# A change to a kernel

A Trainium2 kernel in Tile for eight cores. Each change is traced through the code before it is run; then its result is given, and at the end why.

## The inputs

From the reference program:

~~~python
kernel_name = 'mk_prb_d1_jaxref_r4_b1caac'
_drawn_inputs = setup_float32
def setup_float32(seed: int=0):
    np.random.seed(seed)
    _w = jnp.asarray
    def _L0_attn_setup():
        import jax, jax.numpy as jnp
        import numpy as np
        H = 16
        G = 16
        R = 4
        WIN = 64
        NEG = -1000000000.0
        key = jax.random.key(0)
        ks = jax.random.split(key, 9)
        dm, D = (256, 256 // H)
        s = 0.02
        return {'x': jax.random.normal(ks[0], (1, 512, dm), dtype=jnp.float32), 'Wq': jax.random.normal(ks[1], (dm, dm), dtype=jnp.float32) * s, 'Wk': jax.random.normal(ks[2], (dm, dm), dtype=jnp.float32) * s, 'Wv': jax.random.normal(ks[3], (dm, dm), dtype=jnp.float32) * s, 'Wo': jax.random.normal(ks[4], (dm, dm), dtype=jnp.float32) * s, 'Wck': jax.random.normal(ks[5], (G * D, D), dtype=jnp.float32) * s, 'Wcv': jax.random.normal(ks[6], (G * D, D), dtype=jnp.float32) * s, 'Wg': jax.random.normal(ks[7], (D, 3), dtype=jnp.float32) * s, 'bg': jnp.zeros((3,), dtype=jnp.float32)}
    _L0_attn_in = _L0_attn_setup()
    def _L0_ffn_setup():
        import jax, jax.numpy as jnp
        import numpy as np
        E = 8
        K = 2
        CAP_FACTOR = 1.0
        key = jax.random.key(0)
        k0, k1, k2, k3 = jax.random.split(key, 4)
        B, S, M, H = (4, 512, 256, 1024)
        x = jax.random.normal(k0, (B, S, M), jnp.float32)
        wg = jax.random.normal(k1, (M, E), jnp.float32) * 0.02
        w1 = jax.random.normal(k2, (E, M, H), jnp.float32) * 0.02
        b1 = jnp.zeros((E, H), jnp.float32)
        w2 = jax.random.normal(k3, (E, H, M), jnp.float32) * 0.02
        b2 = jnp.zeros((E, M), jnp.float32)
        return {'x': x, 'wg': wg, 'w1': w1, 'b1': b1, 'w2': w2, 'b2': b2}
    _L0_ffn_in = _L0_ffn_setup()
    _d = {'L0_attn_x': _L0_attn_in['x'], 'L0_attn_Wq': _L0_attn_in['Wq'], 'L0_attn_Wk': _L0_attn_in['Wk'], 'L0_attn_Wv': _L0_attn_in['Wv'], 'L0_attn_Wo': _L0_attn_in['Wo'], 'L0_attn_Wck': _L0_attn_in['Wck'], 'L0_attn_Wcv': _L0_attn_in['Wcv'], 'L0_attn_Wg': _L0_attn_in['Wg'], 'L0_attn_bg': _L0_attn_in['bg'], 'L0_ffn_wg': _L0_ffn_in['wg'], 'L0_ffn_w1': _L0_ffn_in['w1'], 'L0_ffn_b1': _L0_ffn_in['b1'], 'L0_ffn_w2': _L0_ffn_in['w2'], 'L0_ffn_b2': _L0_ffn_in['b2']}
    _x0 = _d['L0_attn_x']
    _d['L0_attn_x'] = jax.random.normal(jax.random.fold_in(jax.random.key(0), 1), (4, 2048, 256), dtype=_x0.dtype)
    del _x0
    return _d
def setup_float32(seed=0):
    import zlib
    import numpy as np
    out = dict(_drawn_inputs(seed))
    spreads = {'L0_attn_bg': (0.0, 0.8), 'L0_ffn_b1': (0.0, 0.8), 'L0_ffn_b2': (0.0, 0.53)}
    factors = {'L0_attn_Wq': 8.0,
     'L0_attn_Wk': 8.0,
     'L0_attn_Wv': 6.656,
     'L0_attn_Wo': 6.631,
     'L0_attn_Wck': 8.0,
     'L0_attn_Wcv': 8.0,
     'L0_attn_Wg': 8.0,
     'L0_ffn_w1': 3.087}
    for name, (base, spread) in spreads.items():
        noise = np.random.default_rng([zlib.crc32(name.encode()), seed]).standard_normal(out[name].shape)
        drawn = base * np.exp(spread * noise) if base else spread * noise
        out[name] = jnp.asarray(drawn.astype(out[name].dtype))
    for name, factor in factors.items():
        out[name] = (out[name] * factor).astype(out[name].dtype)
    return out
def setup_inputs():
    return {k: jnp.asarray(v).astype(jnp.bfloat16) for k, v in setup_float32(0).items()}
~~~

## The kernel

This version passes the check below. Parts that the changes do not touch are left out, as marked.

~~~python
import contextlib
import numpy as np
import ml_dtypes
import concourse.bass as bass
from concourse import mybir
from concourse.kernels.custom_comms import mesh as cc_mesh
F32 = mybir.dt.float32
BF = mybir.dt.bfloat16
U32 = mybir.dt.uint32
I32 = mybir.dt.int32
AF = mybir.ActivationFunctionType
OP = mybir.AluOpType
AX = mybir.AxisListType
T, DM, NH, G, NB = 2048, 256, 16, 16, 128
NT, NJ = 16, 4
NEG = -1.0e9
BIG = 1.0e9
NTOK, NTT = 1024, 8
NE, HID, NS = 8, 1024, 24
CAP = 2048.0
OVER = 300
WB = 2
VW = 288
CQ, CWG, CW3, CK, CV, NW = 0, 256, 264, 272, 528, 784
def input_shard_spec():
    return {"L0_attn_x": (("core_a", "core_b"), None, None)}
def _consts():
# ... lines 28 to 51 left out
    bf["iota"] = np.tile(np.arange(128)[None, :], (128, 1))
    bf["pidx"] = np.tile(p[:, None], (1, 24))
    bf["tidx"] = np.tile(np.repeat(np.arange(8), 2)[None, :], (128, 1))
    bf["m128"] = np.tile(128.0 * np.arange(24)[None, :], (128, 1))
    bf["lt8"] = np.tile((np.arange(8)[:, None] > np.arange(8)[None, :]).reshape(1, 64), (128, 1))
    bf["eye8"] = np.tile(np.eye(8).reshape(1, 64), (128, 1))
# ... lines 58 to 61 left out
    return bf
def _consts_h(hh):
    bf = {}
    p = np.arange(128)
    t = 128 * hh + p
    b = np.arange(16)
    bf["cdiag"] = np.where(t[:, None] < 16 * (b[None, :] + 1), NEG, 0.0)
# ... lines 69 to 71 left out
    bf["z0"] = (t >= 16)[:, None]
    bf["caus"] = np.where((p[:, None] > p[None, :]) & (hh == 0), -BIG, 0.0)
    bf["hv"] = np.full((128, 1), float(hh))
    q = np.arange(512)
    tq = 256 * (q // 128) + 128 * hh + q % 128
    cm0 = np.zeros((128, 512))
    cm1 = np.zeros((128, 512))
# ... lines 79 to 86 left out
def _pack(bf):
    offs, cols = {}, 0
    for k, a in bf.items():
        offs[k] = (cols, a.shape[1])
        cols += a.shape[1]
    blob = np.zeros((128, cols), dtype=ml_dtypes.bfloat16)
    for k, a in bf.items():
        blob[:, offs[k][0] : offs[k][0] + offs[k][1]] = np.asarray(a, dtype=np.float32).astype(ml_dtypes.bfloat16)
    return blob, offs, cols
def _order_weights():
    w = np.zeros((64, 8 * 8), dtype=ml_dtypes.bfloat16)
    for c in range(8):
        for m in range(8):
            key = (c // 2, 2 * m + c % 2)
            for r in range(8):
                for m2 in range(8):
                    w[r * 8 + m2, c * 8 + m] = (r // 2, 2 * m2 + r % 2) < key
    return w
def kernel(tc, ins, outs):
    nc = tc.nc
    V, S, PE, PO, SY = nc.vector, nc.scalar, nc.tensor, nc.gpsimd, nc.sync
# ... lines 108 to 115 left out
    with contextlib.ExitStack() as es:
        cp = es.enter_context(tc.sbuf_pool(name="const", bufs=1))
        wp = es.enter_context(tc.sbuf_pool(name="work", bufs=2))
# ... lines 119 to 122 left out
        dr = es.enter_context(tc.tile_pool(name="dram", bufs=1, space=bass.MemoryType.DRAM))
        sp = es.enter_context(tc.sbuf_pool(name="setup", bufs=1))
        pid = SY.partition_id()
        hh = pid % 2
        xo = cp.tile([128, NTT, DM], BF, name="xo")
        xv = x_d[0].rearrange("(m u p) d -> u p m d", u=2, p=128)
        xs = {}
        def load_x(j, eng):
            xs[j] = sp.tile([128, 4, DM], BF, name="xs", tag="xs", bufs=2)
            eng.dma_start(out=xs[j][:], in_=x_d[0, 512 * j : 512 * (j + 1), :].rearrange("(n p) d -> p n d", p=128))
        load_x(0, S)
        SY.dma_start(out=xo[:], in_=xv[bass.ds(hh, 1)].rearrange("u p m d -> p (u m) d"))
        wall = sp.tile([128, 2, NW], BF, name="wall", tag="a4", bufs=1)
        S.dma_start(out=wall[:, :, CK : CK + 256], in_=ins["L0_attn_Wk"][:, :].rearrange("(k p) c -> p k c", p=128))
        cb = cp.tile([128, ncol], BF, name="cb")
        PO.dma_start(out=cb[:], in_=blob_d[:, :])
        def C(k):
            o, n = offs[k]
            return cb[:, o : o + n]
        load_x(1, SY)
        S.dma_start(out=wall[:, :, CQ : CQ + 256], in_=ins["L0_attn_Wq"][:, :].rearrange("(k p) c -> p k c", p=128))
        SY.dma_start(out=wall[:, :, CV : CV + 256], in_=ins["L0_attn_Wv"][:, :].rearrange("(k p) c -> p k c", p=128))
        S.dma_start(out=wall[:, :, CWG : CWG + 8], in_=ins["L0_ffn_wg"][:, :].rearrange("(k p) c -> p k c", p=128))
        chb = cp.tile([128, nch], BF, name="chb")
        SY.dma_start(out=chb[:], in_=blobh_d[:, bass.ds(hh * nch, nch)])
        def CH(k):
            o, n = offh[k]
            return chb[:, o : o + n]
        wct = sp.tile([16, 2, 16, 16], BF, name="wct")
        for i, nm in enumerate(("L0_attn_Wck", "L0_attn_Wcv")):
            PO.dma_start(out=wct[:, i], in_=ins[nm][:, :].rearrange("(g d) c -> d g c", d=16))
        wgt = cp.tile([16, 3], BF, name="wgt")
        PO.dma_start(out=wgt[:], in_=ins["L0_attn_Wg"][:, :])
        bg = cp.tile([1, 3], BF, name="bg")
        PO.dma_start(out=bg[:], in_=ins["L0_attn_bg"][:].unsqueeze(0))
        wo = cp.tile([128, 2, 256], BF, name="wo")
        S.dma_start(out=wo[:], in_=ins["L0_attn_Wo"][:, :].rearrange("(k p) c -> p k c", p=128))
        b1s = cp.tile([8, HID], BF, name="b1s")
        b2s = cp.tile([8, DM], BF, name="b2s")
        PO.dma_start(out=b1s[:], in_=ins["L0_ffn_b1"][:, :])
        PO.dma_start(out=b2s[:], in_=ins["L0_ffn_b2"][:, :])
        oww = cp.tile([64, 8], BF, name="oww")
        SY.dma_start(out=oww[:], in_=ow_d[:, bass.ds(pid * 8, 8)])
        ident = C("ident")
        mbd = C("mbd")
        ka = cp.tile([128, 4, 128 + T], BF, name="ka")
        vA = cp.tile([128, NT + 1, VW], BF, name="vA")
        vcA = cp.tile([128, VW], BF, name="vcA")
        kcbd = cp.tile([128, 4, 4, NB], BF, name="kcbd")
        qtm = cp.tile([128, NTT, NH, 16], BF, name="qtm")
        lgt = cp.tile([128, NTT, 11], F32, name="lgt")
        gtb = cp.tile([128, 3, NTT], F32, name="gtb")
        cmb = [cp.tile([128, 4, 128], BF, name=f"cmb{u}") for u in range(2)]
        rmx = cp.tile([128, 8], F32, name="rmx")
        om = [cp.tile([128, 4, 256], BF, name=f"om{u}") for u in range(2)]
        z0f = cp.tile([128, 2], F32, name="z0f")
        epsc = cp.tile([128, 1], F32, name="epsc")
        V.memset(epsc[:], 1e-5)
        PO.memset(vA[:, 0, :], 0.0)
        PO.memset(vA[:, 1:, 272:VW], 0.0)
        PO.memset(vA[:, 1:, 0:272].rearrange("p a (h e) -> p a h e", e=17)[:, :, :, 16:17], 1.0)
        PO.memset(vcA[:], 0.0)
        PO.memset(vcA[:, 0:272].rearrange("p (h e) -> p h e", e=17)[:, :, 16:17], 1.0)
        PO.memset(ka[:, :, 0:128], 0.0)
        mv = sp.tile([128, NT, 2], F32, name="mv")
        rs = sp.tile([128, NT], F32, name="rs")
        rsb = sp.tile([128, 2, NT], BF, name="rsb")
        mvo = cp.tile([128, NTT, 2], F32, name="mvo")
        rso = cp.tile([128, NTT], F32, name="rso")
        xT = {}
        def stats(src, dst, i):
            st = wp.tile([128, 6], F32, name="st", tag="st", bufs=4)
            V.bn_stats(st[:], src)
            V.bn_aggr(dst[:, i, :], st[:])
        def transpose4(src, key, ev=None):
            dst = xT[key] = sp.tile([128, 2, 512], BF, name="xT", tag="xT", bufs=3)
            tp = ps_m.tile([128, 2, 512], BF, name="tp", tag="m")
            for i in range(4):
                for k in range(2):
                    PE.transpose(tp[:, k, 128 * i : 128 * i + 128], src[:, i, 128 * k : 128 * k + 128], ident)
            if ev is None:
                S.activation(dst[:], tp[:], AF.Copy)
            else:
                V.tensor_copy(dst[:], tp[:])
        def rstd(dst, src, sl):
            S.activation(dst[:, sl], src[:, sl, 1], AF.Sqrt, bias=epsc[:])
            V.reciprocal(dst[:, sl], dst[:, sl])
        def xstat(j):
            if j >= 2:
                load_x(j, SY)
            for i in range(4):
                stats(xs[j][:, i, :], mv, 4 * j + i)
            sl = slice(4 * j, 4 * j + 4)
            rstd(rs, mv, sl)
            V.tensor_copy(rsb[:, 0, sl], rs[:, sl])
            V.tensor_tensor(rsb[:, 1, sl], rs[:, sl], rsb[:, 0, sl], OP.subtract)
            dm = wp.tile([128, 2, 2], F32, name="dm", tag="dm", bufs=2)
            dr_ = wp.tile([128, 2], F32, name="dr_", tag="dr_", bufs=2)
            mvv = mv[:, sl, :].rearrange("p (m u) c -> p u m c", u=2)
            rsv = rs[:, sl].rearrange("p (m u) -> p u m", u=2)
            osl = slice(2 * j, 2 * j + 2)
            V.tensor_tensor(dr_[:], rsv[:, 1], rsv[:, 0], OP.subtract)
            V.scalar_tensor_tensor(rso[:, osl], dr_[:], z0f[:, 1:2], rsv[:, 0], OP.mult, OP.add)
            V.tensor_tensor(dm[:], mvv[:, 1], mvv[:, 0], OP.subtract)
            V.scalar_tensor_tensor(mvo[:, osl, :], dm[:], z0f[:, 1:2], mvv[:, 0], OP.mult, OP.add)
        V.tensor_copy(z0f[:, 0:1], CH("z0"))
        V.tensor_copy(z0f[:, 1:2], CH("hv"))
        whl = [sp.tile([128, 2, n], BF, name=f"whl{u}") for u, n in enumerate((NW, CV))]
        def centre(c0, n):
            pwm = ps_m.tile([128, 512], F32, name="pwm", tag="m")
            for k in range(2):
                PE.matmul(pwm[:, 0:n], C("mean"), wall[:, k, c0 : c0 + n], start=(k == 0), stop=(k == 1))
            wcen = sp.tile([128, 2, 512], F32, name="wcen", tag="kkB", bufs=1)
            V.tensor_tensor(wcen[:, :, 0:n], wall[:, :, c0 : c0 + n],
                            pwm[:, 0:n].unsqueeze(1).to_broadcast([128, 2, n]), OP.subtract)
            V.tensor_copy(whl[0][:, :, c0 : c0 + n], wcen[:, :, 0:n])
            nl = 256 if c0 == CK else n
            PO.tensor_tensor(whl[1][:, :, c0 : c0 + nl], wcen[:, :, 0:nl], whl[0][:, :, c0 : c0 + nl], OP.subtract)
# ... lines 241 to 245 left out
        wav = sp.tile([128, 2, 16], F32, name="wav")
        wavb = sp.tile([128, 2, 16], BF, name="wavb")
        wavT = sp.tile([16, 256], BF, name="wavT")
        V.tensor_reduce(wav[:], wall[:, :, CQ : CQ + 256].rearrange("p k (h d) -> p k d h", d=16), AX.X, OP.add)
        V.tensor_scalar(wavb[:], wav[:], 1.0 / 16.0, None, OP.mult)
        tpw = ps_m.tile([128, 1024], BF, name="tpw", tag="m")
# ... lines 252 to 254 left out
        pw3 = ps_m.tile([128, 512], F32, name="pw3", tag="m")
# ... lines 256 to 261 left out
        bdk = sp.tile([128, 16, 8, 16], BF, name="bdk")
        bdv = sp.tile([128, 16, 8, 16], BF, name="bdv", tag="a4", bufs=1)
        pwc = ps_m.tile([128, 2, 256], F32, name="pwc", tag="m")
        for i in range(2):
            PE.matmul(pwc[:, i, :], C("rep")[0:16, :], wct[:, i].rearrange("p g c -> p (g c)"), start=True, stop=True)
        wc8 = sp.tile([128, 2, 16, 16], BF, name="wc8")
        S.activation(wc8[:].rearrange("p i g c -> p i (g c)"), pwc[:], AF.Copy)
        mbf = sp.tile([128, 2, 8], F32, name="mbf")
# ... lines 270 to 276 left out
        zlf = cp.tile([128, 2], F32, name="zlf")
        V.tensor_copy(zlf[:], C("zlo"))
        kmx = cp.tile([8, NJ], F32, name="kmx")
        qmx = cp.tile([128, 2], F32, name="qmx")
        kq = cp.tile([128, 2, 2], BF, name="kq")
        V.memset(kq[:], 0.0)
        shift = cp.tile([128, 2], F32, name="shift")
        def qproj(m):
            pq = ps_m.tile([128, 512], F32, name="pq", tag="m")
            ops = [(u, k) for u in range(2) for k in range(2)]
            for ix, (u, k) in enumerate(ops):
                PE.matmul(pq[:, 0:267], xT[f"o{m // 4}"][:, k, 128 * (m % 4) : 128 * (m % 4) + 128], whl[u][:, k, 0:267],
                          start=(ix == 0), stop=(ix == 3))
            V.tensor_scalar(qtm[:, m].rearrange("p h d -> p (h d)"), pq[:, 0:256], rso[:, m : m + 1], None, OP.mult)
            V.tensor_scalar(lgt[:, m, :], pq[:, 256:267], rso[:, m : m + 1], None, OP.mult)
        def qbound(g, late_=False):
            sq = sp.tile([128, 4, NH, 16], BF, name="sqq", tag="s2", bufs=2)
            src = qtm[:, 4 * g : 4 * g + 4]
            if late_:
                PO.tensor_tensor(sq[:], src, src, OP.mult)
            else:
                S.activation(sq[:], src, AF.Square)
            q2 = sp.tile([128, 64], F32, name="q2n", tag="q2n", bufs=1)
            V.tensor_reduce(q2[:], sq[:].rearrange("p i h d -> p (i h) d"), AX.X, OP.add)
            V.tensor_reduce(qmx[:, g : g + 1], q2[:], AX.X, OP.max)
        def kshift(g):
            V.tensor_copy(kq[:, g, 0:1], qmx[:, g : g + 1])
            kmm = cp.tile([8, 1], F32, name=f"kmm{g}")
            V.tensor_reduce(kmm[:], kmx[:, 0 : 2 * g + 2], AX.X, OP.max)
            V.tensor_copy(kq[0:8, g, 1:2], kmm[:])
            tk = ps_m.tile([128, 1024], BF, name="tk", tag="m")
            for u in range(2):
                PE.transpose(tk[0:1, 128 * u : 128 * u + 128], kq[:, g, u : u + 1], ident)
            mm2 = cp.tile([1, 2], F32, name=f"mm2{g}")
            V.tensor_reduce(mm2[:], tk[0:1, 0:256].rearrange("p (a b) -> p a b", a=2), AX.X, OP.max)
            ms = cp.tile([1, 1], F32, name=f"ms{g}")
            V.tensor_tensor(ms[:], mm2[:, 0:1], mm2[:, 1:2], OP.add)
            V.tensor_scalar(ms[:], ms[:], 0.125 * 1.03, -70.0, OP.mult, OP.add)
            msb = cp.tile([1, 1], BF, name=f"msb{g}")
            V.tensor_scalar(msb[:], ms[:], 1.01, 0.0, OP.mult, OP.max)
            psh = ps_m.tile([128, 512], F32, name="psh", tag="m")
            PE.matmul(psh[:, 0:1], C("ones")[0:1, :], msb[:], start=True, stop=True)
            V.tensor_scalar(shift[:, g : g + 1], psh[:, 0:1], -1.0, None, OP.mult)
        kTt, klt, vTt = {}, {}, {}
        def kprep(j, late_):
            pr_ = ps_m.tile([128, 512], F32, name="prr", tag="m")
            for i in range(4):
                for u in range(2):
                    PE.matmul(pr_[:, 128 * i : 128 * i + 128],
                              rsb[:, u, 4 * j + i : 4 * j + i + 1].to_broadcast([128, 128]), ident,
                              start=(u == 0), stop=(u == 1))
            rb = sp.tile([128, 512], F32, name="rb", tag="rb", bufs=2)
            if late_:
                V.tensor_copy(rb[:], pr_[:])
            else:
                S.activation(rb[:], pr_[:], AF.Copy)
            yield 600, 0
            H = j // 2
            if j % 2 == 0:
                if H == 0:
                    kTt[H] = wp.tile([128, 2, 2, 1024], BF, name="kkA", tag="cq", bufs=1)
                else:
                    kTt[H] = sp.tile([128, 2, 2, 1024], BF, name="kkB", tag="kkB", bufs=1)
                vTt[H] = sp.tile([128, 2, 1024], BF, name=f"vT{H}", tag=f"vT{H}", bufs=1)
            js = slice(512 * (j % 2), 512 * (j % 2) + 512)
            kT, klo = kTt[H][:, 0, :, js], kTt[H][:, 1, :, js]
            for o in range(2):
                pm = ps_m.tile([128, 512], F32, name="pm", tag="m")
                for ix in range(4):
                    u, k = ix // 2, ix % 2
                    PE.matmul(pm[:], whl[u][:, k, CK + 128 * o : CK + 128 * o + 128], xT[j][:, k, :],
                              start=(ix == 0), stop=(ix == 3))
                kt32 = sp.tile([128, 512], F32, name="kt32", tag="kt", bufs=2)
                V.tensor_tensor(kt32[:], pm[:], rb[:], OP.mult)
                V.tensor_copy(kT[:, o, :], kt32[:])
                PO.tensor_tensor(klo[:, o, :], kt32[:], kT[:, o, :], OP.subtract)
                for h in range(8):
                    hd = 8 * o + h
                    SY.dma_start(
                        out=ka[32 * (hd % 4) : 32 * (hd % 4) + 16, hd // 4, 128 + 512 * j : 640 + 512 * j],
                        in_=kT[16 * h : 16 * h + 16, o, :])
                yield 1100, 1000
            sq = sp.tile([128, 2, 512], BF, name="sqk", tag="s2", bufs=2)
            if late_:
                PO.tensor_tensor(sq[:], kT, kT, OP.mult)
            else:
                S.activation(sq[:], kT, AF.Square)
            yield 0, 3500
            km2 = cp.tile([8, 2], F32, name=f"km2{j}")
            for o in range(2):
                nrm = ps_m.tile([128, 512], F32, name="nrm", tag="m")
                PE.matmul(nrm[0:8, :], mbd, sq[:, o], start=True, stop=True)
                V.tensor_reduce(km2[:, o : o + 1], nrm[0:8, :], AX.X, OP.max)
            V.tensor_reduce(kmx[:, j : j + 1], km2[:], AX.X, OP.max)
            yield 500, 1000
        def onehot(H):
            dst = ka[:, :, 128 + 1024 * H : 1152 + 1024 * H].rearrange("p q (a b) -> p q a b", b=256)
            src = C("epat").unsqueeze(1).unsqueeze(1).to_broadcast([128, 4, 4, 256])
            if H == 0:
                S.activation(dst, src, AF.Copy)
            else:
                V.tensor_copy(dst, src)
        def vprep(j, late_):
            vT = vTt[j // 2][:, :, 512 * (j % 2) : 512 * (j % 2) + 512]
            vtm = sp.tile([128, 4, 256], BF, name="vtm", tag="s2", bufs=2)
            for i2 in range(2):
                pm = ps_m.tile([128, 2, 256], F32, name="pmv", tag="m")
                for i in range(2):
                    tt = 4 * j + 2 * i2 + i
                    for k in range(2):
                        PE.matmul(pm[:, i, :], xT[j][:, k, 128 * (tt % 4) : 128 * (tt % 4) + 128],
                                  whl[0][:, k, CV : CV + 256], start=(k == 0), stop=(k == 1))
                t0 = 4 * j + 2 * i2
                V.tensor_tensor(vtm[:, 2 * i2 : 2 * i2 + 2], pm[:],
                                rs[:, t0 : t0 + 2].unsqueeze(2).to_broadcast([128, 2, 256]), OP.mult)
                PO.tensor_copy(vA[:, 1 + t0 : 3 + t0, 0:272].rearrange("p a (h e) -> p a h e", e=17)[:, :, :, 0:16],
                               vtm[:, 2 * i2 : 2 * i2 + 2].rearrange("p i (h d) -> p i h d", d=16))
                yield 550, 1500
            tp = ps_m.tile([128, 2, 512], BF, name="vtp", tag="m")
            for i in range(4):
                for o in range(2):
                    PE.transpose(tp[:, o, 128 * i : 128 * i + 128], vtm[:, i, 128 * o : 128 * o + 128], ident)
            if late_:
                V.tensor_copy(vT, tp[:])
            else:
                S.activation(vT, tp[:], AF.Copy)
            yield 550, 1500
        def compress(b0_, n, kT, klo, vT):
            bs = slice(b0_, b0_ + n)
            hi = sp.tile([128, 2, 2, n], BF, name="kchi", tag="kchi", bufs=1)
            lo = sp.tile([128, 2, 2, n], BF, name="kclo", tag="kclo", bufs=1)
            for q2_ in range(2):
                pk = [ps_m.tile([128, 512], F32, name="pk", tag="m") for _ in range(2)]
                for g in range(16):
                    for u, src in enumerate((kT, klo)):
                        for hf in range(2):
                            hs = slice(64 * hf, 64 * hf + 64)
                            PE.matmul(pk[hf][:, 0:n], bdk[hs, g].rearrange("p a b -> p (a b)"),
                                      src[hs, q2_, :].rearrange("p (n g) -> p g n", g=16)[:, g, :],
                                      start=(g + u == 0), stop=(g + u == 16), skip_group_check=True)
                for hf in range(2):
                    V.tensor_copy(hi[:, hf, q2_], pk[hf][:, 0:n])
                    V.tensor_tensor(lo[:, hf, q2_], pk[hf][:, 0:n], hi[:, hf, q2_], OP.subtract)
                yield 1100, 600
            V.tensor_scalar(lo[:], lo[:], zlf[:, 1:2], None, OP.mult)
            V.scalar_tensor_tensor(lo[:], hi[:], zlf[:, 0:1], lo[:], OP.mult, OP.add)
            for quad in range(4):
                V.tensor_tensor(kcbd[:, quad, :, bs], lo[:, quad % 2, quad // 2].unsqueeze(1).to_broadcast([128, 4, n]),
                                C("m4").unsqueeze(2).to_broadcast([128, 4, n]), OP.mult)
            pm = ps_m.tile([128, 512], F32, name="pmc", tag="m")
            for o in range(2):
                for g in range(16):
                    PE.matmul(pm[bs, 128 * o : 128 * o + 128],
                              vT[:, o, :].rearrange("p (n g) -> p g n", g=16)[:, g, :],
                              bdv[:, g].rearrange("p a b -> p (a b)"), start=(g == 0), stop=(g == 15))
                yield 1100, 300
            V.tensor_copy(vcA[bs, 0:272].rearrange("p (h e) -> p h e", e=17)[:, :, 0:16],
                          pm[bs, 0:256].rearrange("p (h d) -> p h d", d=16))
        def drain(gen):
            for _ in gen:
                pass
        def masks(g, quad, res):
            np_ = 4 * (g + 1)
            qsrc = qtm[:, 4 * g : 4 * g + 4, 4 * quad : 4 * quad + 4, :]
            qq = wp.tile([128, 4, 4, 32], BF, name="qq", tag="qq", bufs=1)
            for z in range(2):
                PO.tensor_copy(qq[:, :, :, 16 * z : 16 * z + 16], qsrc)
            q2 = wp.tile([128, 512], BF, name="q2", tag="q2", bufs=2)
            tp = ps_m.tile([128, 1024], BF, name="q2p", tag="m")
# ... lines 446 to 449 left out
            cq = wp.tile([128, 4, 8, 4, 32], BF, name="cq", tag="cq", bufs=1)
            for i in range(4):
                n = min(np_, 4 * g + i + 1)
                PO.tensor_copy(cq[:, i, 0:n, :, 0:16], qsrc[:, i].unsqueeze(1).to_broadcast([128, n, 4, 16]))
            cm = cmb[quad % 2]
            for i in range(4):
                m = 4 * g + i
                n = 16 * (m + 1)
                sc = ps_m.tile([128, 4, 128], F32, name="sc", tag="m")
                PE.matmul(sc[:, :, 0:n], q2[:, 128 * i : 128 * i + 128], kcbd[:, quad, :, 0:n],
                          start=True, stop=False, skip_group_check=True)
                PE.matmul(sc[:, :, n - 16 : n], ident, CH("cdiag").unsqueeze(1).to_broadcast([128, 4, 16]),
                          start=False, stop=True, skip_group_check=True)
                mx = wp.tile([128, 4, 8], F32, name="mx", tag="mx", bufs=3)
                for r in range(4):
                    V.max(mx[:, r, :], sc[:, r, 0:n])
                dst = cq[:, i, 0 : m + 1, :, 16:32]
                V.tensor_tensor(dst, sc[:, :, 0:n].rearrange("p r (a b) -> p a r b", b=16),
                                mx[:, :, 3:4].unsqueeze(1).to_broadcast([128, m + 1, 4, 16]), OP.is_lt)
                nd = cm[:, i].rearrange("p (r z) -> p r z", z=32)[:, :, 31]
                if m == 0:
                    fa = CH("fa").unsqueeze(1).to_broadcast([128, 4, 16])
                    fb = CH("fb").unsqueeze(1).to_broadcast([128, 4, 16])
                    V.tensor_tensor(cq[:, 0, 0, :, 16:32], cq[:, 0, 0, :, 16:32], fa, OP.mult)
                    V.tensor_tensor(cq[:, 0, 0, :, 16:32], cq[:, 0, 0, :, 16:32], fb, OP.add)
                    V.tensor_scalar(nd, mx[:, :, 0], -1.0, z0f[:, 0:1], OP.mult, OP.mult)
                else:
                    V.tensor_scalar(nd, mx[:, :, 0], -1.0, None, OP.mult)
                yield 350, (700 if i < 3 else 2000)
            cmt = wp.tile([128, 512], BF, name="cmt", tag="cmt", bufs=2)
            tp = ps_m.tile([128, 1024], BF, name="cmp", tag="m")
# ... lines 481 to 484 left out
            qa = wp.tile([128, 3328], BF, name="qa", tag="qa", bufs=2)
# ... lines 486 to 493 left out
            for a in range(0, len(todo), 8):
                ch = todo[a : a + 8]
                tp = ps_m.tile([128, 1024], BF, name="qap", tag="m")
                for ix, (c, i, P) in enumerate(ch):
                    PE.transpose(tp[:, 128 * ix : 128 * ix + 128], cq[:, i, P].rearrange("p a b -> p (a b)"), ident)
                V.tensor_copy(qa[:, ch[0][0] : ch[0][0] + 128 * len(ch)], tp[:, 0 : 128 * len(ch)])
                yield 70 * len(ch), 800
            res.append((q2, cmt, qa, pos))
        klt2 = {}
        def local_keys(g, quad):
            t = wp.tile([128, 1024], BF, name="kl", tag="kl", bufs=2)
            SY.dma_start(out=t[:], in_=ka[:, quad, bass.ds(hh * 128 + 1024 * g, 1024)])
            klt2[(g, quad)] = t
        vlt = {}
        def local_vals(g):
            t = wp.tile([128, 8, VW], BF, name="vl", tag="vl", bufs=1)
            SY.dma_start(out=t[:], in_=vA[:, bass.ds(hh + 8 * g, 8), :])
            vlt[g] = t
        def jobs(g, quad, ops):
# ... lines 513 to 516 left out
            sh = shift[:, g : g + 1]
            kl, vl = klt2[(g, quad)], vlt[g]
            J = []
            def get(key, pool, name, tag):
                if key not in st:
                    st[key] = pool.tile([128, 512], F32, name=name, tag=tag)
                return st[key]
            def comp(a):
                def sc():
                    t = st["c", a] = ps_s.tile([128, 2, 512], F32, name="sct", tag="s")
                    for w in range(3):
                        for a_ in range(2):
                            r = 2 * a + a_
                            rr = slice(32 * r, 32 * r + 32)
                            if w == 0:
                                l, rh = kcbd[rr, quad, r, 0:nb], q2[rr, :]
                            elif w == 1:
                                s0 = 96 - 64 * g
# ... lines 535 to 539 left out
                def ex():
                    p = st["pc", a] = pp.tile([128, 2, 512], BF, name="pc", tag="pt", bufs=4)
                    S.activation(p[0 : nb - 1], st["c", a][0 : nb - 1], AF.Exp, scale=0.25)
                def post():
                    if a == 0:
                        return
                    oc = ps_m.tile([128, 512], F32, name="oc", tag="m")
                    for r in range(4):
                        h = 4 * quad + r
                        PE.matmul(oc[32 * r : 32 * r + 32, :], vcA[0 : nb - 1, 17 * h : 17 * h + 32],
                                  st["pc", r // 2][0 : nb - 1, r % 2, :], start=True, stop=True, skip_group_check=True)
                    st["ob", 0] = wp.tile([128, 512], BF, name="osb", tag="osb", bufs=4)
                    V.tensor_copy(st["ob", 0][:], oc[:])
                return sc, ex, post, 2, 1000
            def halo(a):
                def sc():
                    t = st["h", a] = ps_s.tile([128, 2, 512], F32, name="slh", tag="s")
                    for i in range(4):
                        for a_ in range(2):
                            r = 2 * a + a_
                            PE.matmul(t[:, a_, 32 * i : 32 * i + 32], kl[32 * r : 32 * r + 16, 256 * i : 256 * i + 128],
                                      q2[32 * r : 32 * r + 16, 128 * i : 128 * i + 32], start=True, stop=True,
                                      skip_group_check=True)
                def ex():
                    if a == 0:
                        st["plh"] = pp.tile([128, 4, 128], BF, name="plh", tag="plh", bufs=1)
                    plh = st["plh"]
                    S.activation(plh[:, 2 * a : 2 * a + 2], st["h", a][:, :, 0:128], AF.Exp, scale=0.25, bias=sh)
                    if a == 1:
                        PO.tensor_tensor(plh[:].rearrange("p a (i c) -> p (a i) c", c=32),
                                         plh[:].rearrange("p a (i c) -> p (a i) c", c=32),
                                         lmask[:, 128:160].unsqueeze(1).to_broadcast([128, 16, 32]), OP.mult)
                return sc, ex, (lambda: None), 1, 250
            def own(a):
                def sc():
                    t = st["o", a] = ps_s.tile([128, 2, 512], F32, name="slo", tag="s")
                    for i in range(4):
                        for a_ in range(2):
                            r = 2 * a + a_
                            PE.matmul(t[:, a_, 128 * i : 128 * i + 128],
                                      kl[32 * r : 32 * r + 16, 256 * i + 128 : 256 * i + 256],
                                      q2[32 * r : 32 * r + 16, 128 * i : 128 * i + 128], start=True, stop=True,
                                      skip_group_check=True)
                def ex():
                    pl = st["pl", a] = pp.tile([128, 2, 512], BF, name="pl", tag="pl", bufs=2)
                    S.activation(pl[:], st["o", a][:], AF.Exp, scale=0.25, bias=sh)
                    (V if a else PO).tensor_tensor(pl[:].rearrange("p a (i c) -> p (a i) c", c=128),
                                     pl[:].rearrange("p a (i c) -> p (a i) c", c=128),
                                     lmask[:, 0:128].unsqueeze(1).to_broadcast([128, 8, 128]), OP.mult)
                def post():
                    if a == 0:
                        return
                    ol = ps_m.tile([128, 512], F32, name="ol", tag="m")
                    for i in range(4):
                        for r in range(4):
                            h = 4 * quad + r
                            PE.matmul(ol[32 * r : 32 * r + 32, 128 * i : 128 * i + 128],
                                      vl[:, 2 * i + 1, 17 * h : 17 * h + 32], st["pl", r // 2][:, r % 2, 128 * i : 128 * i + 128],
# ... lines 598 to 603 left out
                    st["ob", 2] = wp.tile([128, 512], BF, name="osb", tag="osb", bufs=4)
# ... lines 605 to 609 left out
            def sel(ui, a):
                u = units[ui]
                def sc():
                    ss = st["s", a] = ps_s.tile([128, 2, 512], F32, name="ss", tag="s")
                    for kt, c0 in u:
                        P = kt // 2
# ... lines 616 to 626 left out
                def ex():
                    pt = st["pt", ui, a] = pp.tile([128, 2, 512], BF, name="pt", tag="pt", bufs=4)
                    S.activation(pt[:], st["s", a][:], AF.Exp, scale=0.25, bias=sh)
                def post():
                    if a == 0:
                        return
                    if ui == 0:
                        st["os"] = ps_o.tile([128, 512], F32, name="os", tag="o")
                    os_ = st["os"]
                    for kt, c0 in u:
                        P = kt // 2
# ... lines 638 to 644 left out
                    if ui == len(units) - 1:
                        st["ob", 1] = wp.tile([128, 512], BF, name="osb", tag="osb", bufs=4)
# ... lines 647 to 653 left out
        def norm(g, quad, osb):
            yield 0, 1300
            tpa = ps_m.tile([128, 2, 4, 4, 32], BF, name="tpa", tag="m")
# ... lines 657 to 659 left out
            lz = wp.tile([128, 3, 4, 4], F32, name="lz", tag="lz", bufs=2)
            rc = wp.tile([128, 3, 4, 4], F32, name="rc", tag="rc", bufs=2)
            cf = wp.tile([128, 3, 4, 4], F32, name="cf", tag="cf", bufs=2)
            pr = wp.tile([128, 3, 16, 16], F32, name="pr", tag="pr", bufs=1)
            def half(tp, b0_, n):
                bsl = slice(b0_, b0_ + n)
                V.tensor_scalar(lz[:, bsl], tp[:, :, :, :, 16], 1e-35, None, OP.max)
                V.reciprocal(rc[:, bsl], lz[:, bsl])
                V.tensor_tensor(cf[:, bsl], rc[:, bsl],
                                gtb[:, bsl, 4 * g : 4 * g + 4].unsqueeze(3).to_broadcast([128, n, 4, 4]), OP.mult)
                V.tensor_tensor(pr[:, bsl].rearrange("p b i d -> p (b i) d"),
                                tp[:].rearrange("p b i r c -> p (b i r) c")[:, :, 0:16],
                                cf[:, bsl].rearrange("p b i r -> p (b i r)").unsqueeze(2).to_broadcast([128, 16 * n, 16]),
                                OP.mult)
            half(tpa, 0, 2)
            yield 600, 500
            tpb = ps_m.tile([128, 1, 4, 4, 32], BF, name="tpb", tag="m")
# ... lines 677 to 686 left out
        g2 = cp.tile([128, NTT, 2], F32, name="g2")
        slu = cp.tile([128, NTT, 2], U32, name="slu")
        tei = cp.tile([128, NS], I32, name="tei")
        ixu = cp.tile([128, NS], U32, name="ixu")
        pb1 = cp.tile([128, 8, NS], F32, name="pb1")
        ohe = cp.tile([8, 2, NS], BF, name="ohe")
        xnd = dr.tile([NTOK, DM], BF, name="xnd")
        yd = dr.tile([NS * 128, DM], BF, name="yd")
        cnt_d = dr.tile([8, 16], BF, name="cnt_d")
        cnta_d = dr.tile([64, 16], BF, name="cnta_d")
        def gates(g):
            bgp = ps_m.tile([128, 512], F32, name="bgp", tag="m")
            PE.matmul(bgp[:, 0:3], C("ones")[0:1, :], bg[:], start=True, stop=True)
            bgs = sp.tile([128, 3], F32, name="bgs", tag="bgs", bufs=1)
            V.tensor_copy(bgs[:], bgp[:, 0:3])
            gt = sp.tile([128, 4, 3], F32, name="gt", tag="gt", bufs=1)
            gm = sp.tile([128, 4], F32, name="gm", tag="gm", bufs=1)
            ms = slice(4 * g, 4 * g + 4)
            V.tensor_tensor(gt[:], lgt[:, ms, 8:11], bgs[:].unsqueeze(1).to_broadcast([128, 4, 3]), OP.add)
            V.tensor_reduce(gm[:], gt[:], AX.X, OP.max)
            V.tensor_tensor(gt[:], gt[:], gm[:].unsqueeze(2).to_broadcast([128, 4, 3]), OP.subtract)
            S.activation(gt[:], gt[:], AF.Exp)
            V.tensor_reduce(gm[:], gt[:], AX.X, OP.add)
            V.reciprocal(gm[:], gm[:])
            V.tensor_tensor(gtb[:, :, ms].rearrange("p b m -> p m b"), gt[:], gm[:].unsqueeze(2).to_broadcast([128, 4, 3]), OP.mult)
        rt = {}
        def routing():
            xno = sp.tile([128, NTT, DM], BF, name="xno", tag="vT0", bufs=1)
# ... lines 715 to 717 left out
            lm8 = sp.tile([128, NTT, 8], F32, name="lm8")
            li8 = sp.tile([128, NTT, 8], U32, name="li8")
# ... lines 720 to 722 left out
            lif = sp.tile([128, NTT, 2], F32, name="lif")
            V.tensor_copy(lif[:], li8[:, :, 0:2])
            mk = sp.tile([128, NTT, 2, 8], BF, name="mk")
            V.tensor_tensor(mk[:], lif[:].unsqueeze(3).to_broadcast([128, NTT, 2, 8]),
                            C("iota")[:, 0:8].unsqueeze(1).unsqueeze(1).to_broadcast([128, NTT, 2, 8]), OP.is_equal)
            gx = sp.tile([128, NTT], F32, name="gx")
            gd = sp.tile([128, NTT], F32, name="gd")
# ... lines 730 to 736 left out
            prk = ps_m.tile([128, 512], F32, name="prk", tag="m")
# ... lines 738 to 742 left out
            rk = sp.tile([128, 2, NTT, 2, 8], F32, name="rk")
            V.tensor_copy(rk[:].rearrange("p u a b c -> p (u a b c)"), prk[:, 0:256])
            ctm = sp.tile([128, NTT, 16], BF, name="ctm")
# ... lines 746 to 748 left out
            ct = sp.tile([128, 2, 8], F32, name="ct")
            V.tensor_reduce(ct[:].rearrange("p a b -> p (a b)"), prk[:, 256:384].rearrange("p (a c) -> p c a", c=16), AX.X, OP.add)
            ctt = sp.tile([128, 8], F32, name="ctt")
            V.tensor_tensor(ctt[:], ct[:, 0], ct[:, 1], OP.add)
            c88 = sp.tile([128, 8, 8], F32, name="c88")
            V.tensor_tensor(c88[:], ctt[:].unsqueeze(2).to_broadcast([128, 8, 8]),
                            C("m128")[:, 0:8].unsqueeze(1).to_broadcast([128, 8, 8]), OP.is_gt)
            ntl = sp.tile([128, 8], F32, name="ntl")
# ... lines 757 to 759 left out
            be = sp.tile([128, 2, 8], F32, name="be")
            V.tensor_reduce(be[:, 0], c88[:], AX.X, OP.add)
            V.tensor_tensor(be[:, 1], be[:, 0], ntl[:], OP.add)
            ofs = sp.tile([128, 2, 8], F32, name="ofs")
            V.tensor_scalar(ofs[:, 0], be[:, 0], 128.0, None, OP.mult)
            V.tensor_tensor(ofs[:, 1], ofs[:, 0], ct[:, 0], OP.add)
            tmk = sp.tile([128, NTT, 2, 8], F32, name="tmk")
            rt.update(rk=rk, tmk=tmk, mk=mk)
            slot = sp.tile([128, NTT, 2], F32, name="slot")
# ... lines 769 to 772 left out
            t24 = sp.tile([128, NS, 8], BF, name="t24")
            V.tensor_tensor(t24[:], C("iota")[:, 0:NS].unsqueeze(2).to_broadcast([128, NS, 8]),
                            be[:, 1].unsqueeze(1).to_broadcast([128, NS, 8]), OP.is_ge)
            tef = sp.tile([128, NS], F32, name="tef")
# ... lines 777 to 779 left out
            bed = sp.tile([8, 2, 8], F32, name="bed")
            V.tensor_tensor(bed[:], be[0:8], ident[0:8, 0:8].unsqueeze(1).to_broadcast([8, 2, 8]), OP.mult)
            bes = sp.tile([8, 2], F32, name="bes")
# ... lines 783 to 786 left out
            NK = NTT * 2
            slf = slot[:].rearrange("p a b -> p (a b)")
            sb_ = sp.tile([128, NK, NS], BF, name="sb_")
            V.tensor_tensor(sb_[:, :, 0 : NS - 1], slf.unsqueeze(2).to_broadcast([128, NK, NS - 1]),
                            C("m128")[:, 1:NS].unsqueeze(1).to_broadcast([128, NK, NS - 1]), OP.is_ge)
            sbi = sp.tile([128, NK], F32, name="sbi")
            V.tensor_reduce(sbi[:], sb_[:, :, 0 : NS - 1], AX.X, OP.add)
            sab = sp.tile([128, NK], BF, name="sab")
            V.scalar_tensor_tensor(sab[:], sbi[:], -128.0, slf, OP.mult, OP.add)
            pix = ps_m.tile([128, 2, NS], F32, name="pix", tag="m")
            ob = sp.tile([128, NK, 2, NS], BF, name="ob")
# ... lines 798 to 801 left out
            for i4 in range(0, NK, 4):
                oa = sp.tile([128, 4, 128], BF, name="oa", tag="oa", bufs=1)
# ... lines 804 to 809 left out
            ixf = sp.tile([128, 2, NS], F32, name="ixf")
            V.tensor_copy(ixf[:], pix[:])
            V.scalar_tensor_tensor(ixu[:], ixf[:, 1], 128.0, ixf[:, 0], OP.mult, OP.add)
        def capacity():
            rk, tmk, mk = rt["rk"], rt["tmk"], rt["mk"]
            cc_mesh.tile_mesh_allgather_device(tc, cnta_d[:], cnt_d[:], replica_groups=[list(range(8))])
            cnta = sp.tile([64, 16], BF, name="cnta")
            SY.dma_start(out=cnta[:], in_=cnta_d[:])
            yield 0, 16000
            gof = ps_m.tile([128, NTT, 2, 8], F32, name="gof", tag="m")
# ... lines 820 to 825 left out
            posn = sp.tile([128, NTT, 2], F32, name="posn")
# ... lines 827 to 830 left out
        def gather(t):
            xg = wp.tile([128, DM], BF, name="xg", tag="xg", bufs=2)
            PO.indirect_dma_start(xg[:], None, xnd[:], bass.IndirectOffsetOnAxis(ap=ixu[:, t : t + 1], axis=0))
            return xg
        def xgt(xg):
            tp = ps_m.tile([128, 1024], BF, name="xgt", tag="m")
            for k in range(2):
                PE.transpose(tp[:, 128 * k : 128 * k + 128], xg[:, 128 * k : 128 * k + 128], ident)
            xgT = wp.tile([128, 2, 128], BF, name="xgT", tag="xgT", bufs=2)
            V.tensor_copy(xgT[:].rearrange("p a b -> p (a b)"), tp[:, 0:256])
            return xgT
        def ffn_y(t, eo_, hs_, part):
            w1t, w2t = wts[t]
            if part == 0:
                py = pys[t] = ps_m.tile([128, 512], F32, name="py", tag="m")
# ... lines 846 to 851 left out
            ys = wp.tile([128, DM], BF, name="ys", tag="ys", bufs=2)
            V.tensor_copy(ys[:], py[:, 0:256])
            SY.dma_start(out=yd[128 * t : 128 * t + 128, :], in_=ys[:])
        pys = {}
        wts = {}
        def load_w(t):
            ev = SY.value_load(tei[0:1, t : t + 1], min_val=0, max_val=7)
            w1t = wp.tile([128, 2, HID], BF, name="w1t", tag="w1t", bufs=WB)
            w2t = wp.tile([128, 8, DM], BF, name="w2t", tag="w2t", bufs=WB)
            SY.dma_start(out=w1t[:], in_=ins["L0_ffn_w1"][bass.ds(ev, 1)].rearrange("e (k p) c -> p (e k) c", p=128))
            SY.dma_start(out=w2t[:], in_=ins["L0_ffn_w2"][bass.ds(ev, 1)].rearrange("e (k p) c -> p (e k) c", p=128))
            wts[t] = (w1t, w2t)
        def ffn_all():
# ... lines 865 to 870 left out
            for t in range(NS):
                w1t, w2t = wts[t]
                eo_ = None
                hs_ = wp.tile([128, 8, 128], BF, name="hs_", tag="hs_", bufs=2)
                for hf in range(2):
                    ph = ps_m.tile([128, 4, 128], F32, name="ph", tag="m")
                    hr = wp.tile([128, 4, 128], BF, name="hr", tag="hr", bufs=2)
# ... lines 878 to 899 left out
            for i in range(NTT):
                combine(i)
                yield 50, 1500
            yield from finish(0)
        def combine(i):
            xm = xo
            ygs = []
            for k in range(2):
                yg = wp.tile([128, DM], BF, name="yg", tag="yg", bufs=4)
                PO.indirect_dma_start(yg[:], None, yd[:], bass.IndirectOffsetOnAxis(ap=slu[:, i, k : k + 1], axis=0))
                ygs.append(yg)
            acc = wp.tile([128, DM], F32, name="acc", tag="acc", bufs=2)
            V.scalar_tensor_tensor(acc[:], ygs[0][:], g2[:, i, 0:1], xo[:, i, :], OP.mult, OP.add)
            V.scalar_tensor_tensor(xm[:, i, :], ygs[1][:], g2[:, i, 1:2], acc[:], OP.mult, OP.add)
        outv = out.rearrange("b (m u p) d -> p b u m d", u=2, p=128)
        def finish(g):
            tp = ps_m.tile([128, 2, 4, 128], BF, name="otp", tag="m")
            for k in range(2):
                for i in range(4):
                    PE.transpose(tp[:, k, i, :], om[g][:, i, 128 * k : 128 * k + 128], ident)
            ot = wp.tile([128, 2, 4, 128], BF, name="ot", tag="cq", bufs=1)
            V.tensor_copy(ot[:], tp[:])
            yield 600, 1500
            for i2 in range(2):
                pw = ps_m.tile([128, 2, 256], F32, name="pw", tag="m")
                for i in range(2):
                    for k in range(2):
                        PE.matmul(pw[:, i, :], ot[:, k, 2 * i2 + i, :], wo[:, k, :], start=(k == 0), stop=(k == 1))
                mine = wp.tile([128, 2, 256], BF, name="mine", tag="mine", bufs=2)
                m0 = 4 * g + 2 * i2
                yield 600, 1500
                V.tensor_tensor(mine[:], pw[:], xo[:, m0 : m0 + 2, :], OP.add)
                every = wp.tile([128, 8, 512], BF, name="every", tag="cq", bufs=1)
                cc_mesh.tile_mesh_allgather_device(tc, every[:], mine[:].rearrange("p a b -> p (a b)"),
                                                   "R P F -> S P R F", replica_groups=[list(range(8))])
                for r in range(8):
                    (SY if r % 2 else S).dma_start(
                        out=outv[:, r // 2, r % 2, m0 : m0 + 2, :],
                        in_=every[:, r, :].rearrange("p (m d) -> p m d", d=256))
        onehot(0)
        drain(kprep(0, False))
        drain(kprep(1, False))
        for m in range(4):
            qproj(m)
        first = []
        m00 = masks(0, 0, first)
        next(m00)
        drain(vprep(0, False))
        drain(vprep(1, False))
        drain(compress(0, 64, kTt[0][:, 0], kTt[0][:, 1], vTt[0][:]))
        drain(m00)
        qbound(0)
        kshift(0)
        gates(0)
        local_vals(0)
        local_keys(0, 0)
        xstat(2)
        xstat(3)
        onehot(1)
        transpose4(xs[2], 2)
        drain(kprep(2, False))
        transpose4(xs[3], 3)
        drain(kprep(3, False))
        drain(vprep(2, False))
        drain(vprep(3, False))
        drain(compress(64, 64, kTt[1][:, 0], kTt[1][:, 1], vTt[1][:]))
        transpose4(xo[:, 4:8], "o1")
        for m in range(4, 8):
            qproj(m)
        qbound(1, True)
        gates(1)
        kshift(1)
        drain(routing())
        clk = {"pe": 0.0, "act": [0.0, 0.0]}
        class Stream:
            def __init__(self, gen):
                self.gen, self.ok, self.done = gen, 0.0, False
            def step(self):
                try:
                    cost, lat = next(self.gen)
                except StopIteration:
                    self.done = True
                    return
                clk["pe"] += cost
                self.ok = clk["pe"] + lat
        streams = []
        def add(gen, front=False):
            st = Stream(gen)
            st.ok = clk["pe"]
            streams.insert(0, st) if front else streams.append(st)
            return st
        def fill(until):
            while clk["pe"] < until:
                live = [t for t in streams if not t.done and t.ok <= clk["pe"]]
                if not live:
                    break
                live[0].step()
            streams[:] = [t for t in streams if not t.done]
        def finish_stream(t):
            while not t.done:
                clk["pe"] = max(clk["pe"], t.ok)
                t.step()
        def bg_moe():
            pb = ps_m.tile([128, 8, NS], F32, name="pb", tag="m")
            for hc in range(8):
                PE.matmul(pb[:, hc, :], b1s[:, 128 * hc : 128 * hc + 128], ohe[:, 0, :], start=True, stop=True)
            V.tensor_copy(pb1[:], pb[:])
            yield 500, 500
            add(capacity(), True)
            yield from ffn_all()
# ... lines 1010 to 1012 left out
        def flush(k):
            while pend and pend[0][0] <= k:
                pend.pop(0)[1]()
# ... lines 1016 to 1018 left out
        with tc.manual_schedule(engines={mybir.EngineType.PE, mybir.EngineType.Activation}):
            for ix, (g, q) in enumerate(seq):
# ... lines 1021 to 1031 left out
                J = jobs(g, q, res[0])
# ... lines 1033 to 1044 left out
            while streams:
                clk["pe"] += 500
                fill(clk["pe"] + 10**4)
            drain(finish(1))
~~~

## The check

Each version is built for the chip and then run in the instruction-level simulator with its race detector on. The run must end, and the outputs must be finite and agree with the reference within bounds. A version can fail by a data race, a semaphore race, a deadlock, NaN or inf, wrong values, a read of memory that it has not written, or a refusal by the build. The simulator fills memory that was never written with NaN and refuses most reads of bytes that still belong to an earlier tile. Tile gives a tile its slot at its first write; tiles of one tag take their slots in the order in which the code first writes them, while other ready work may be reordered; a deadlock over slots is found when the kernel is built.

## Change 1, to the kernel above

~~~diff
--- before.py
+++ after.py
@@ -124,6 +124,7 @@
         sp = es.enter_context(tc.sbuf_pool(name="setup", bufs=1))
         pid = SY.partition_id()
         hh = pid % 2
+        hp_ = PO.partition_id() % 2
         xo = cp.tile([128, NTT, DM], BF, name="xo")
         xv = x_d[0].rearrange("(m u p) d -> u p m d", u=2, p=128)
         xs = {}
@@ -502,12 +503,12 @@
         klt2 = {}
         def local_keys(g, quad):
             t = wp.tile([128, 1024], BF, name="kl", tag="kl", bufs=2)
-            SY.dma_start(out=t[:], in_=ka[:, quad, bass.ds(hh * 128 + 1024 * g, 1024)])
+            PO.dma_start(out=t[:], in_=ka[:, quad, bass.ds(hp_ * 128 + 1024 * g, 1024)])
             klt2[(g, quad)] = t
         vlt = {}
         def local_vals(g):
             t = wp.tile([128, 8, VW], BF, name="vl", tag="vl", bufs=1)
-            SY.dma_start(out=t[:], in_=vA[:, bass.ds(hh + 8 * g, 8), :])
+            PO.dma_start(out=t[:], in_=vA[:, bass.ds(hp_ + 8 * g, 8), :])
             vlt[g] = t
         def jobs(g, quad, ops):
             q2, cmt, qa, pos = ops
@@ -899,7 +900,7 @@
                 yield 650, 0
             for i in range(NTT):
                 combine(i)
-                yield 50, 1500
+                yield 0, 2500
             yield from finish(0)
         def combine(i):
             xm = xo
@@ -917,7 +918,7 @@
             for k in range(2):
                 for i in range(4):
                     PE.transpose(tp[:, k, i, :], om[g][:, i, 128 * k : 128 * k + 128], ident)
-            ot = wp.tile([128, 2, 4, 128], BF, name="ot", tag="cq", bufs=1)
+            ot = sp.tile([128, 2, 4, 128], BF, name="ot", tag="vT1", bufs=1)
             V.tensor_copy(ot[:], tp[:])
             yield 600, 1500
             for i2 in range(2):
@@ -929,7 +930,7 @@
                 m0 = 4 * g + 2 * i2
                 yield 600, 1500
                 V.tensor_tensor(mine[:], pw[:], xo[:, m0 : m0 + 2, :], OP.add)
-                every = wp.tile([128, 8, 512], BF, name="every", tag="cq", bufs=1)
+                every = sp.tile([128, 8, 512], BF, name="every", tag="kkB", bufs=1)
                 cc_mesh.tile_mesh_allgather_device(tc, every[:], mine[:].rearrange("p a b -> p (a b)"),
                                                    "R P F -> S P R F", replica_groups=[list(range(8))])
                 for r in range(8):
@@ -955,7 +956,13 @@
         local_keys(0, 0)
         xstat(2)
         xstat(3)
+        transpose4(xo[:, 4:8], "o1")
+        for m in range(4, 8):
+            qproj(m)
+        drain(routing())
         onehot(1)
+        qbound(1, True)
+        gates(1)
         transpose4(xs[2], 2)
         drain(kprep(2, False))
         transpose4(xs[3], 3)
@@ -963,13 +970,7 @@
         drain(vprep(2, False))
         drain(vprep(3, False))
         drain(compress(64, 64, kTt[1][:, 0], kTt[1][:, 1], vTt[1][:]))
-        transpose4(xo[:, 4:8], "o1")
-        for m in range(4, 8):
-            qproj(m)
-        qbound(1, True)
-        gates(1)
         kshift(1)
-        drain(routing())
         clk = {"pe": 0.0, "act": [0.0, 0.0]}
         class Stream:
             def __init__(self, gen):
~~~

### Trace

1. Hunks in order.
 - `hp_ = PO.partition_id() % 2` adds a second core-parity value, held by the Pool queue.
 - `local_keys` and `local_vals` move from `SY` to `PO`, with `hp_` for `hh`; buffers `ka`, `vA`, tags `kl` (2) and `vl` (1).
 - The yield after `combine(i)` becomes `0, 2500`.
 - `ot` moves from `wp`/`cq` to `sp`/`vT1`.
 - `every` moves from `wp`/`cq` to `sp`/`kkB`.
 - The `o1` transposes, `qproj(4..7)`, `routing`, `qbound(1, True)` and `gates(1)` move ahead of `kprep(2)`; `kshift(1)` stays after compress.

2. Is `hp_` a legal operand on Pool? The DMA that uses it is issued from `PO`, and the register was read on `PO`, so no foreign register is used. The value is 0 or 1. Keys, g=0: start 0 or 128, end at most 1152. Keys, g=1: start 1024 or 1152, end at most 2176 = 128 + 2048, the width of `ka`. Values: g=1 start 8 or 9, end at most 17 = NT + 1. All are in bounds. Shapes and dtypes agree: no cast, no transpose, both sides SBUF.

3. Could the Pool DMA overtake Pool's own writes? `PO.tensor_copy(vA[:, 1 + t0 : 3 + t0, ...` fills `vA`, and now `PO.dma_start(out=t[:], in_=vA...` reads it. The Trainium skill warns that Pool program order does not cover this. Tile, however, records the read after write from the tile accesses and emits semaphores, with DMA queues counted apart from the engine. For g=0 the read touches tiles 0..8; `vprep(0)` and `vprep(1)` write 1..8, and the memset writes 0. Both precede the call in code. `ka` columns below 1152 come from the memset, `onehot(0)` and the kprep DMAs, likewise earlier and tracked. The later g=1 writes to `ka` wait for the read where the ranges touch.

4. Can Pool stall in a cycle? A `kl` tile waits for the release of the one two places earlier, and `vl` for the previous group. Their readers are PE matmuls in code order, which may in turn depend on Pool work such as `plh` masks. Pool is absent from `manual_schedule`, so its order is chosen from ready work. An older group's mask needs no newer `kl`, so a feasible order exists. The exact calls for later quads are in left-out lines, unchanged by the diff.

5. Slot `vT1`: `vTt[1]` is [128,2,1024] BF, 4096 bytes; `ot` needs 2048. The last read of `vTt[1]` is `compress(64, ...)`, drained before any stream starts. The first `ot` write is `V.tensor_copy(ot[:], tp[:])` in `finish(0)`, later in code. `finish(1)` reuses the slot after the `pw` matmuls of `finish(0)`.

6. Slot `kkB`: `wcen` (4096 bytes), then `kTt[1]` (8192), then four `every` tiles (8*512*2 = 8192). No growth. `kTt[1]` is last read by compress and by the `ka` DMAs. Each `every` is released by its eight output DMAs, which need no later instruction. Peers write it remotely, but the same collective call handled a reused slot before; does the new slot break its readiness? It remains an ordinary Tile tile whose earlier readers are tracked. The helper's internals are not printed.

7. Does the zero cost spin `fill`? Each step sets `ok = clk + 2500`, so the stream stops being live; `fill` breaks when nothing is live. The tail loop adds 500 per turn, so five turns release it. Eight combines then cost 0 instead of 400, with latency 20000 instead of 12000: `finish(0)` tends to come later, which favours `om[0]` being complete.

8. Early `routing`: who wrote its inputs? `rso`/`mvo` rows 4..7 come from `xstat(2)` (4:6) and `xstat(3)` (6:8), kept ahead. `lgt` rows 4..7 come from `qproj(4..7)`, directly before. `xno` takes tag `vT0` after `compress(0, ...)` has read `vTt[0]`. Some routing lines are left out; printed tiles carry own names or `oa`, `vT0`.

9. Tag `xT`, three slots: assuming tiles 0, 1 and `o0` came first, the next are `o1`, 2, 3. All old readers (`kprep`, `vprep`, `qproj(0..3)`) are already in code. After `o1`, tiles 2 and 3 take the other two and stay live together through `vprep(2)`. `xs[2]`, `xs[3]` hold two `xs` slots until transposed, and no printed tile asks for a third.

10. `qbound(1, True)` writes `qmx[:, 1:2]` before `kshift(1)`, which still follows `kprep(3)` writing `kmx[:, 3:4]`. `sqq` in tag `s2` is released by its reduce before later `s2` tiles need it. `gates(1)` reads finished `lgt` and writes `gtb` rows 4..7.

11. No fault stands. The riskiest new access is the Pool DMA reading Pool-written `vA`, closed by Tile's tracking of `in_=vA[:, bass.ds(hp_ + 8 * g, 8), :]`; next is the left-out part of `routing` under the new order. The version is expected to pass.

Verdict before the run: it passes the check (chance of passing: 80 in 100).

### Result

The version passed the check.

## Why change 1 passed

A near version read memory that it had not written, or went out of bounds:

~~~text
concourse.bass_interp.WorkerFailure: Worker process crashed during simulation: 1 (exit code 1), 2 (exit code 1), 3 (exit code 1), 4 (exit code 1), 5 (exit code 1), 6 (exit code 1), 7 (exit code 1), 8 (exit code 1)
Worker 1 raised RuntimeError: Attempt to read data for sbuf tensor rso_176 (id: 37) accessed memory that's uninitialized
(The other workers' errors are in this exception's `raised`, and on stderr.)
~~~

From that version to this one:

~~~diff
--- before.py
+++ after.py
@@ -955,9 +955,9 @@
         local_vals(0)
         local_keys(0, 0)
+        xstat(2)
+        xstat(3)
         transpose4(xo[:, 4:8], "o1")
         for m in range(4, 8):
             qproj(m)
-        xstat(2)
-        xstat(3)
         drain(routing())
         onehot(1)
~~~

The place most easily broken is the moved block. `qproj(m)` for m = 4..7 scales by `rso[:, m : m + 1]`. Those columns are written only in `xstat`, through `osl = slice(2 * j, 2 * j + 2)`: j = 2 gives 4:6 and j = 3 gives 6:8. In this version `xstat(2)` and `xstat(3)` stand directly before `transpose4(xo[:, 4:8], "o1")` and the `qproj` loop, so each read has an earlier writer and Tile orders it.

The near version differs only in having the two `xstat` calls after that loop, and its run stopped with `sbuf tensor rso_176` "accessed memory that's uninitialized". The message names the tensor but not the reader. The two versions differ only in whether the `xstat` calls come before or after the transposes and the `qproj` loop, and of those lines only `qproj` reads `rso`, so the reader is one of `qproj(4)` to `qproj(7)`. Tile draws a wait from a write that the code has already made, so a read placed ahead of its write has nothing to wait for. The rule comes from the code's order and the message. In the earlier passing kernel the `xstat` calls also preceded `qproj(4)`, with `kprep` and `compress` between them.

The other inputs hold too: `xo` is loaded at the start, `qproj` itself writes `lgt` rows 4..7 before `routing` and `gates(1)`, and `kshift(1)` stays after `kprep(3)`, which fills `kmx[:, 3:4]`.

The trace in hindsight. The forecast was right. Step 8 decided it: `rso` columns 4:6 and 6:8 from `xstat(2)` and `xstat(3)`, "kept ahead". It filed this under `routing`, though the first printed reader is `qproj`. One remark in step 8 is false, without effect on the verdict: the printed tiles of `routing` do not all carry their own names or `oa`, `vT0`, since the PSUM tiles `prk` and `pix` carry the shared tag `m`. Recounted: key end 2176, value end 17, `ot` 2048 and `every` 8192 bytes, 400 to 0 and 12000 to 20000 over eight combines. Step 11 ranked the Pool DMA out of `vA` as riskiest; the near run shows that the position of `xstat` was the tighter point. Steps 4, 6 and 8 rested in part on left-out lines or helper internals, and step 9 on the assumed order of the first `xT` tiles; the pass settles those doubts for the simulator, while no run on a chip is shown.

To carry over. When a block that consumes per-slice statistics is hoisted, work out which call writes each slice it reads and check that the call still comes earlier in the code: Tile orders a read only after writes already made.
